# A change to a kernel

A Trainium2 kernel in raw Bass. Each change is traced through the code before it is run; then its result is given, and at the end why.

## The inputs

From the reference program:

~~~python
kernel_name = 'mk_early_fusion_d1_tok_img2048_r4_60660c'
~~~

The reference program's inputs, by name, type and shape:

~~~text
x: float32 [8, 192, 64, 2]
txt: float32 [8, 128, 512]
L0_tok_log_dt: float32 [192]
L0_tok_B_ri: float32 [192, 64, 2]
L0_tok_inv_A_real: float32 [192, 64]
L0_tok_A_imag: float32 [192, 64]
L0_attn_Wq: float32 [512, 512]
L0_attn_Wk: float32 [128, 512]
L0_attn_Wv: float32 [128, 512]
L0_attn_Wo: float32 [512, 512]
L0_attn_bo: float32 [512]
L0_ffn_w_gate: float32 [2048, 512]
L0_ffn_w_up: float32 [2048, 512]
L0_ffn_w_down: float32 [512, 2048]
~~~

## The kernel

This version passes the check below. Parts that the changes do not touch are left out, as marked.

~~~python
import math
from contextlib import ExitStack
import concourse.bass as bass
from concourse import mybir
F32 = mybir.dt.float32
BF16 = mybir.dt.bfloat16
I32 = mybir.dt.int32
ACT = mybir.ActivationFunctionType
ALU = mybir.AluOpType
AX = mybir.AxisListType
NB = 8
NH = 192
NS = 64
L = 512
TXT = 128
SEQ = NH + TXT
# ... lines 17 to 21 left out
        self.eng, self.sem, self.n, self.base = eng, sem, 0, 0
# ... lines 23 to 31 left out
    def sb(self, name, shape, dt=F32):
        return self.ctx.enter_context(self.nc.sbuf_tensor(self.phase + name, shape, dt))
# ... lines 34 to 37 left out
def identities(nc, P):
    m = Mem(nc)
    with m.ctx:
        s = m.sem("id_step")
        with nc.Block() as block:
            @block.gpsimd
            def _(pool):
                nc.gpsimd.memset(P["ident"][:], 0.0).then_inc(s, 1)
# ... lines 46 to 49 left out
                nc.gpsimd.tensor_copy(P["identb"][:], P["ident"][:]).then_inc(s, 1)
# ... lines 51 to 59 left out
def ssm_phase(nc, I, P):
# ... lines 61 to 66 left out
    with m.ctx:
# ... lines 68 to 129 left out
        with nc.Block() as block:
            @block.sync
            def _(sp):
                sp.dma_start(dt[:], I["log_dt"].partition_broadcast(128)).then_inc(ld, 16)
                for q, name in enumerate(("inv_A", "A_imag")):
                    for d in range(2):
                        sp.dma_start(pA[:, q, :, d, :], I[name].rearrange("(k p) n -> p k n", p=HP)).then_inc(ld, 16)
                sp.dma_start(pB[:], I["B_ri"].rearrange("(k p) n r -> p k (n r)", p=HP)).then_inc(ld, 16)
                sp.dma_start(xs, I["x"].rearrange("c h n r -> (c h) (n r)").rearrange("(t p) f -> p t f", p=128)
                             ).then_inc(ldx, 16)
                sp.dma_start(stg[:, 0:4, :], I["Wq"].rearrange("(t p) f -> p t f", p=128)).then_inc(s_aw[0], 16)
                sp.dma_start(stg[:, 4, :], I["Wk"]).then_inc(s_aw[0], 16)
                sp.dma_start(stg[:, 5, :], I["Wv"]).then_inc(s_aw[0], 16)
                sp.dma_start(stg[:, 6:10, :], I["Wo"].rearrange("(t p) f -> p t f", p=128)).then_inc(s_aw[1], 16)
                for n in range(12):
                    if n == 1:
                        sp.wait_ge(s_at, 10)
                    if n == 8:
                        sp.wait_ge(s_tab, 1)
                        sp.dma_start(P["TX"], I["txt"].rearrange("c p l -> p c l")).then_inc(s_txt, 16)
                    if n >= 4:
                        sp.wait_ge(s_abs, n - 3)
                    sp.dma_start(stg[:, 4 * slot(n):4 * slot(n) + 4, :], weights_piece(I, n)).then_inc(s_wl[slot(n)], 16)
                sp.wait_ge(s_txt, 16)
            @block.gpsimd
            def _(pool):
# ... lines 156 to 158 left out
                with pool.Fori(0, NK) as k:
                    for u in range(2):
                        pool.wait_ge(s_k, k * 2 + u + 1)
                        for hh in range(HH):
                            h = bass.ds(k * 2 * KSTEP + u * KSTEP + hh * HP, KSTEP)
                            for v in range(2):
                                nc.gpsimd.tensor_tensor(
                                    fac[2 + v][:, u, hh, :].rearrange("p (h i j) -> p h i j", h=KSTEP, i=NI),
                                    tb[:, v, 0, h, :].unsqueeze(3).to_broadcast([128, KSTEP, NI, 8]),
                                    tb[:, v, 1, h, :].unsqueeze(2).to_broadcast([128, KSTEP, NI, 8]), ALU.mult).then_inc(s_fu, 1)
            @block.vector
            def _(dve):
# ... lines 171 to 255 left out
                def factors(k, u):
                        dve.wait_ge(s_k, k * 2 + u + 1)
                        for hh in range(HH):
                            h = bass.ds(k * 2 * KSTEP + u * KSTEP + hh * HP, KSTEP)
                            for v, G in enumerate((GA, GB)):
                                tt(fac[v][:, u, hh, :].rearrange("p (h c a) -> p h c a", h=KSTEP, c=NB),
                                   CD[:, v, :].rearrange("p (c h) -> p h c", c=NB)[:, h, :].unsqueeze(3).to_broadcast([128, KSTEP, NB, NA]),
                                   G[:, h, :].unsqueeze(2).to_broadcast([128, KSTEP, NB, NA]), ALU.mult).then_inc(s_fl, 1)
# ... lines 264 to 278 left out
            def _(act):
# ... lines 280 to 282 left out
                for j in range(2):
                    act.wait_ge(s_tp, j + 1)
                    nc.scalar.copy(prm[:, 2 * j:2 * j + 2, :], PS[j][:, 0:2 * NH].rearrange("p (q h) -> p q h", q=2)).then_inc(s_prm, 1)
# ... lines 286 to 342 left out
            def _(pe):
                T = nc.tensor.transpose
# ... lines 345 to 385 left out
                for q in range(16):
                    if q >= 8:
                        pe.wait_ge(s_h0[q % 2], (q - 8) // 2 + 1)
                    for b in range(4):
                        ins = T(PS[q % 8][0:HP, 128 * b:128 * b + 128], KC[:, :, 4 * q + b], P["ident"][:])
                    ins.then_inc(s_tr, 1)
class Count:
    def __init__(self, m, name, n):
        self.sem, self.n = m.sem(name), n
    def this(self, b, k=None):
        return (b + 1) * self.n + (self.n if k is None else k)
    def last(self, b, k=None):
        return b * self.n + (self.n if k is None else k)
# ... lines 399 to 402 left out
            for c in counts:
                dve.sem_inc(c.sem, c.n)
# ... lines 405 to 412 stand in the diff
    KSTACK = ((0, 48, 0), (48, 80, 0), (80, 96, 0))
    GH = 2 * GRP
    NT = GH * SEQ // 128
    m = Mem(nc, "attention_")
    with m.ctx:
        at = [0]
        def carve(*shape):
            n = math.prod(shape)
            part = P["room"][:, at[0]:at[0] + n]
            at[0] += n
            names = "abc"[:len(shape)]
# ... lines 424 to 430 stand in the diff
        qp = m.sb("qp", [128, NP + 1, 3, SEQ], BF16)
        rr = m.sb("rr", [128, SEQ])
        qs = [m.sb(f"qs{p}", [KR + 2, GH, SEQ], BF16) for p in range(NP)]
        qsf = [q[:].rearrange("k h t -> k (h t)") for q in qs]
        ks = [m.sb(f"ks{i}", [KR + 2, KVH, SEQ], BF16) for i in range(2)]
        mx = [m.sb(f"mx{i}", [128, NT]) for i in range(2)]
        n1 = [m.sb(f"n1_{i}", [NT, 128], BF16) for i in range(2)]
# ... lines 438 to 443 stand in the diff
        PJ = m.ps("PJ", [128, 512])
        MT = OA[0:NT, 384:512]
# ... lines 446 to 448 left out
        qb = [t[:].rearrange("p c t -> p (c t)").bitcast(BF16)[:, 0:2048] for t in aT]
# ... lines 450 to 456 left out
        rsg, nbg = [t[:].rearrange("p (g c) -> p g c", c=NB) for t in (rs, nb)]
        mvg = mv[:].rearrange("p (g c) v -> p g c v", c=NB)
# ... lines 459 to 475 left out
        s_q = m.sem("quantised")
        s_t = m.sem("transposed")
# ... lines 478 to 484 stand in the diff
        c_vp, c_v = C("values_projected", 1), C("values_copied", 1)
        c_qd = each("parts_stored", 16, NP + 1)
        c_kl, c_ql = C("key_stack_loaded", 48), each("query_stack_loaded", 48)
        c_m, c_mr = C("scores_rows", NT * NP), C("maxima", NT * NP)
        c_mt, c_nm, c_sh = C("maxima_transposed", NP), C("shifts_split", 2 * NP), each("shifts_loaded", 32)
        c_s, c_e = C("scores", 10 * NP), C("exps", 10 * NP)
        c_av, c_oe = C("values_weighted", 8), C("outputs_copied", 8)
# ... lines 492 to 500 stand in the diff
            step(0, 0, lambda d: 0 <= d < NB)
            with eng.Fori(0, (NB - 4) // 2) as i:
                for u in range(2):
                    step(i * 2 + 1 + u, 1 - u, lambda d: True)
            for b in range(NB - 3, NB + 1):
                step(b, b % 2, lambda d: 0 <= b + d < NB)
        def wait_moved(eng, c, b, p, before=0):
# ... lines 508 to 511 left out
        with nc.Block() as block:
            @block.sync
            def _(sp):
# ... lines 515 to 531 stand in the diff
                        wait(sp, c_kl, c_kl.last(b))
                    else:
                        wait(sp, c_ql[n - 1], c_ql[n - 1].last(b))
                    sp.dma_start(D_["parts"][n].rearrange("s x t -> x s t"), qp[:, n, :, :]).then_inc(c_qd[n].sem, 16)
                def load_queries(b, p):
                    wait(sp, c_s, c_s.last(b, 10 * p + 10))
                    wait(sp, c_qd[p + 1], c_qd[p + 1].this(b))
                    src = D_["parts"][p + 1].rearrange("s (e h) t -> s e (h t)", e=D)
                    for r0, r1, part in QSTACK:
                        k = (r1 - r0) // D
                        sp.dma_start(qsf[p][r0:r1, :], src[part:part + 1].to_broadcast([k, D, GH * SEQ])).then_inc(c_ql[p].sem, 16)
                def load_keys(b, par):
                    wait(sp, c_s, c_s.last(b, 0))
                    wait(sp, c_qd[0], c_qd[0].this(b))
# ... lines 546 to 548 left out
                def load_shifts(b, p):
                    wait(sp, c_nm, c_nm.this(b, 2 * p + 2))
                    for n, part in enumerate((n1, n2)):
                        if n:
                            wait(sp, c_an, c_an.last(b, p + 1))
                        sp.dma_start(qsf[p][KR + n:KR + n + 1, :].rearrange("o (t x) -> o t x", x=128), part[p % 2][:]).then_inc(c_sh[p].sem, 16)
                def store_outputs(b, p):
                    wait(sp, c_oe, c_oe.this(b, 2 * p + 2))
                    wait_moved(sp, c_ol, b, p, 2)
                    wait_moved(sp, c_ul, b, p, 2)
                    sp.dma_start(D_["outs"][p].rearrange("g x t -> x g t"), os_[p % 2][:]).then_inc(c_os[p % 2].sem, 16)
                def load_outputs(b, par, p, last):
                    if last:
                        wait(sp, c_an, c_an.this(b, p - 1))
                    wait_moved(sp, c_os, b, p)
                    src = D_["outs"][p].rearrange("g (j r) t -> g j r t", j=GRP)
                    sp.dma_start(sn[p % 2], src[:, :, D:2 * D, :]).then_inc(c_ul[p % 2].sem, 16)
                    sp.dma_start(aT[par][:, p, :], src[:, :, 0:D, :]).then_inc(c_ol[p % 2].sem, 16)
                def step(b, par, has):
                    for p in range(NP):
# ... lines 569 to 581 left out
                        if has(-1 if p == 0 else 0):
                            store_outputs(*((b - 1, 3) if p == 0 else (b, p - 1)))
                        if p == 0 and has(1):
# ... lines 585 to 596 stand in the diff
                for c in counts:
                    sp.sem_inc(c.sem, c.n)
                store_parts(0, 0)
# ... lines 600 to 606 left out
                load_x(1)
                load_queries(0, 2)
                load_shifts(0, 0)
# ... lines 610 to 615 stand in the diff
                def rows(b, par, p, i):
                    if i == 0:
                        wait(pe, c_ql[p], c_ql[p].this(b))
                        if p == 0:
                            wait(pe, c_kl, c_kl.this(b))
                    for k in range(2):
                        t = 2 * i + k
                        wait(pe, c_mr, c_mr.this(b, NT * p + t - 1))
                        mm(R[:, k, 0:SEQ], qsf[p][0:KR, 128 * t:128 * t + 128], ks[par][0:KR, 2 * p + t // 10, :], start=True, stop=True).then_inc(c_m.sem, 1)
                def transpose_maxima(b, p):
                    wait(pe, c_mr, c_mr.this(b, NT * p + NT))
                    wait(pe, c_oe, c_oe.this(b, 2 * p - 4))
                    nc.tensor.transpose(MT, mx[p % 2][:], P["ident"][:]).then_inc(c_mt.sem, 1)
                def scores(b, par, p, unit):
                    kind, u = unit // 2, unit % 2
                    n = 10 * p + unit
                    if unit == 0:
                        wait(pe, c_sh[p], c_sh[p].this(b))
                    wait(pe, c_e, c_e.this(b, n - 1))
                    for h in range(2):
                        for gp in ((kind // 2,) if kind < 4 else (0, 1)):
                            g = 2 * p + gp
                            c0, cn = CH[kind % 2] if kind < 4 else CH[2]
                            o = ST[n % 2][:, h, 0:SEQ] if kind < 4 else ST[n % 2][64 * gp:64 * gp + 64, h, 0:SEQ]
                            ins = mm(o, ks[par][:, g, c0:c0 + cn], qs[p][:, GRP * gp + 2 * u + h, :], start=True, stop=True)
                    ins.then_inc(c_s.sem, 1)
                def weighted(b, par, p, gp, ch, behind_shifts):
                    g = 2 * p + gp
                    if ch == 0:
                        wait(pe, c_oe, c_oe.this(b, g))
# ... lines 646 to 649 left out
                    if ch < 2:
                        wait(pe, c_e, c_e.this(b, 10 * p + (10 if ch else 4 * gp + 2)))
                    for j in range(GRP):
                        if ch < 2:
                            mm(OA[32 * j:32 * j + 32, 0:SEQ], vt[par][:, ch, g, :], pr[p % 2][:, 2 * gp + ch, j, :], start=(ch == 0), stop=False)
                        else:
                            ins = mm(OA[32 * j:32 * j + 32, 0:SEQ], vt[par][64 * gp:64 * gp + 64, 2, g, :],
                                     pr[p % 2][64 * gp:64 * gp + 64, 4, j, :], start=False, stop=True)
                    if ch == 2:
                        ins.then_inc(c_av.sem, 1)
                def transpose_x(b, c, has_before):
                    if c == 0:
                        wait(pe, c_x, c_x.this(b))
                        if has_before:
# ... lines 664 to 673 stand in the diff
                        else:
                            wait(pe, c_r1, c_r1.this(b, n))
# ... lines 676 to 707 stand in the diff
                        bm, parm, pm, km = group(b, par, p, 1)
# ... lines 709 to 715 stand in the diff
                        for unit in range(10):
                            if has(kr):
                                rows(br, parr, pr_, unit)
# ... lines 719 to 722 left out
                            if p == 0:
                                if unit == 0:
                                    T(0)
                                elif unit == 1:
                                    W(0, 0), W(0, 1), T(1)
                                elif unit == 2:
                                    W(0, 2), T(2)
                                elif unit == 3:
                                    T(3)
                                elif unit == 4:
                                    W(1, 0), Q(0, 0)
                                elif unit == 5:
                                    Q(0, 1), Q(0, 2), Q(0, 3)
                                elif unit == 6:
                                    W(1, 1), W(1, 2)
                                elif unit == 7:
                                    Q(1, 0), Q(1, 1)
                                elif unit == 8:
                                    Q(1, 2), Q(1, 3)
                            elif p < 3:
                                if unit == 0:
                                    Q(p + 1, 0)
                                elif unit == 1:
                                    W(0, 0), W(0, 1)
                                elif unit == 2:
                                    W(0, 2), Q(p + 1, 1)
                                elif unit == 3:
                                    Q(p + 1, 2)
                                elif unit == 4:
                                    Q(p + 1, 3)
                                elif unit == 5:
# ... lines 754 to 761 stand in the diff
                                elif unit == 1:
                                    W(0, 0), W(0, 1)
                                elif unit == 2:
                                    W(0, 2), Q(4, 1)
                                elif unit == 3:
                                    Q(4, 2), Q(4, 3)
# ... lines 768 to 774 stand in the diff
                                    O(2, 0), O(2, 1)
                                elif unit == 9:
                                    O(2, 2), O(2, 3)
# ... lines 778 to 783 left out
                            ins = nc.tensor.transpose(PT[n % 2][:, 512 * c + 128 * t:512 * c + 128 * t + 128],
                                                      qb[n % 2][:, 512 * t + 128 * c:512 * t + 128 * c + 128], P["identb"][:])
                    ins.then_inc(s_t, 1)
# ... lines 787 to 800 stand in the diff
                for p in range(2):
                    for unit in range(10):
                        rows(0, 0, p, unit)
                        if p == 1 and unit == 0:
                            transpose_maxima(0, 0)
                        if unit < 4:
                            project(0, 3 + p, unit)
                        if (p, unit) in ((0, 2), (0, 5), (0, 8), (1, 5)):
                            piece({2: 4, 5: 5, 8: 6}[unit] if p == 0 else 7)
                pe.wait_ge(s_e, 8)
                batches(pe, step)
            @block.scalar
# ... lines 813 to 819 stand in the diff
                    nc.scalar.copy(qp[:, n, 0, :], PJ[:, 0:SEQ]).then_inc(c_q1.sem, 1)
                def part2(b, n):
                    wait(act, c_r1, c_r1.this(b, n + 1))
                    nc.scalar.copy(qp[:, n, 1, :], rr[:]).then_inc(c_q2.sem, 1)
                def values(b, par):
                    wait(act, c_vp, c_vp.this(b))
                    nc.scalar.copy(vt[par][:, :, :, 0:16], PJ[:, 0:384].rearrange("p (s g d) -> p s g d", s=3, g=KVH)).then_inc(c_v.sem, 1)
                def copy_outputs(b, p, gp):
                    if gp == 0:
                        wait_moved(act, c_os, b, p, 1)
                    wait(act, c_av, c_av.this(b, 2 * p + gp + 1))
                    nc.scalar.copy(os_[p % 2][:, gp, :], OA[:, 0:SEQ]).then_inc(c_oe.sem, 1)
                def step(b, par, has):
                    for p in range(NP):
                        bw, parw, pw, kw = group(b, par, p, -1)
                        O = lambda gp: has(kw) and copy_outputs(bw, pw, gp)
                        T = lambda c: has(1) and copy_x(b + 1, c)
                        A1 = lambda n: has(1) and part1(b + 1, n)
                        A2 = lambda n: has(1) and part2(b + 1, n)
                        for unit in range(10):
                            n = 10 * p + unit
                            if has(0):
                                if unit == 0:
                                    wait(act, c_av, c_av.last(b, 6 + 2 * p) if p < 2 else c_av.this(b, 2 * (p - 1)))
                                wait(act, c_s, c_s.this(b, n + 1))
                                nc.scalar.activation(pr[p % 2][:, unit // 2, 2 * (unit % 2):2 * (unit % 2) + 2, :],
                                                     ST[n % 2][:, :, 0:SEQ], ACT.Exp).then_inc(c_e.sem, 1)
# ... lines 847 to 879 left out
                def load_piece(n):
                    if n >= SLOTS:
                        act.wait_ge(s_q, n - SLOTS + 1)
                    act.dma_start(stg[:, n % SLOTS, :].rearrange("p (i f) -> p i f", i=4), weights_piece(I, n)).then_inc(s_ld[n % SLOTS], 16)
# ... lines 884 to 890 left out
                def normalise_rows(c):
                    for k in range(2):
                        n = NB * (k + 1) + c
                        nc.scalar.activation(H0[:, NB * k + c, :], H0[:, NB * k + c, :], ACT.Identity,
                                             scale=rs[0:96, n:n + 1], bias=nb[0:96, n:n + 1]).then_inc(s_nr, 1)
                    act.wait_ge(s_nr, NB - 1 + 2 * c)
                    act.dma_start(xhd[c, 0:NH, :].rearrange("(k p) l -> p k l", p=96),
                                  H0.rearrange("p (k c) l -> p k c l", c=NB)[:, :, c, :]).then_inc(s_x1 if c == 1 else s_xo, 16)
                for n in range(SLOTS):
                    load_piece(n)
                for v in vt:
                    nc.scalar.activation(v[:, :, :, 16:32], P["ident"][:, 0:1].unsqueeze(2).unsqueeze(3).to_broadcast([128, 3, KVH, 16]),
                                         ACT.Copy, scale=0.0, bias=1.0)
                act.wait_ge(s_tot, 1)
                nc.scalar.activation(P["acc"][:, 0, 0:1], P["cst"][:, 2:3], ACT.Exp)
                for c in range(4):
                    copy_x(0, c)
                act.wait_ge(s_inv, 1)
                round_piece(0)
                part1(0, 0)
                part2(0, 0)
                round_piece(1)
# ... lines 913 to 926 left out
                for c in range(4, NB):
                    normalise_text(c)
                act.wait_ge(s_nr, 7)
                act.dma_start(xhd[1:, NH:, :].rearrange("c p l -> p c l"), TX[:, 1:, :]).then_inc(s_x1, 16)
# ... lines 931 to 949 left out
                act.wait_ge(s_xo, 16 * (NB - 2))
                batches(act, step)
            @block.gpsimd
            def _(pool):
                tt = nc.gpsimd.tensor_tensor
                def part3(b, n):
                    wait(pool, c_q2, c_q2.this(b, n + 1))
                    tt(qp[:, n, 2, :], rr[:], qp[:, n, 1, :], ALU.subtract).then_inc(c_q3.sem, 1)
# ... lines 958 to 964 stand in the diff
                        if has(1):
                            part3(b + 1, p + 1 if p else 0)
# ... lines 967 to 970 left out
                def rstd(g):
                    pool.wait_ge(s_var, g + 1)
                    v, r = GROUPS[g](mvg[:, :, :, 1]), GROUPS[g](rsg)
                    nc.gpsimd.tensor_scalar(r, v, LN_EPS, None, ALU.add).then_inc(s_ve, 1)
                    pool.wait_ge(s_ve, g + 1)
                    tt(r, r, GROUPS[g](mh[:].rearrange("p (g c) -> p g c", c=NB)), ALU.pow).then_inc(s_rs, 1)
# ... lines 977 to 987 left out
            def _(dve):
                tt = nc.vector.tensor_tensor
                def rest1(b, n):
                    wait(dve, c_q1, c_q1.this(b, n + 1))
                    wait(dve, c_q3, c_q3.this(b, n))
                    tt(rr[:], PJ[:, 0:SEQ], qp[:, n, 0, :], ALU.subtract).then_inc(c_r1.sem, 1)
                def maximum(b, p, i):
                    if i == 0:
                        wait(dve, c_mt, c_mt.this(b, p - 1) if p >= 2 else c_mt.last(b, p + 3))
                    for t in range(2 * i, 2 * i + 2):
                        wait(dve, c_m, c_m.this(b, NT * p + t + 1))
                        nc.vector.reduce_max(mx[p % 2][:, t:t + 1], R[:, t % 2, 0:SEQ], axis=AX.X).then_inc(c_mr.sem, 1)
                def shifts(b, p):
                    wait(dve, c_mt, c_mt.this(b, p + 1))
                    wait(dve, c_sh[(p - 2) % NP], c_sh[(p - 2) % NP].this(b) if p >= 2 else c_sh[p + 2].last(b))
# ... lines 1003 to 1006 left out
                def invert(b, p, k):
                    if k == 0:
                        wait_moved(dve, c_ul, b, p)
                    part = sn[p % 2][:, 80 * k:80 * k + 80]
# ... lines 1011 to 1022 stand in the diff
                        bm, parm, pm, km = group(b, par, p, 1)
                        bo, paro, po, ko = group(b, par, p, -2)
                        for unit in range(10):
# ... lines 1026 to 1029 left out
                            if has(1) and (p, unit) in ((0, 6), (1, 5), (2, 5), (3, 4)):
                                rest1(b + 1, (0, 2, 3, 4)[p])
                            if unit >= 6 and has(ko):
# ... lines 1033 to 1042 stand in the diff
                    for t in ts:
                        pt = 128 if t < NB else 96
                        ins = nc.vector.bn_aggr(mv[0:pt, t, :], st[0:pt, t, :])
# ... lines 1046 to 1062 left out
                moments(NB)
                moments(2 * NB)
                dve.wait_ge(s_bn, 3)
                aggregate((0, NB, 2 * NB))
                aggregate(range(1, NB))
                dve.wait_ge(s_pm, 1)
                nc.vector.tensor_scalar(P["ws"][:], OA[:, 0:3], 1.0 / (2048 * 512), LN_EPS, ALU.mult, ALU.add).then_inc(s_ws, 1)
                dve.wait_ge(s_ws, 1)
                nc.vector.reciprocal(P["inv"][:], P["ws"][:]).then_inc(s_inv, 1)
                dve.wait_ge(s_rs, 1)
                for k in range(3):
                    t = (NB, 2 * NB, 0)[k]
# ... lines 1075 to 1081 stand in the diff
                    moments(t)
                nc.vector.memset(ks[0][KR:KR + 2, :, :], 1.0)
                rest1(0, 0)
# ... lines 1085 to 1123 left out
def ffn_phase(nc, I, P, h1d, out):
    NTI, HID = NB * SEQ // 128, 2048
    m = Mem(nc, "ffn_")
    with m.ctx:
        two = lambda name, shape, dt=F32: [m.sb(f"{name}{i}", shape, dt) for i in range(2)]
# ... lines 1129 to 1154 left out
        C = lambda name, n: Count(m, name, n)
# ... lines 1156 to 1176 left out
        with nc.Block() as block:
            @block.sync
            def _(sp):
                def step(t, half, par, has):
                    if has(2):
                        if has(0):
                            sp.wait_ge(c_xq.sem, c_xq.this(t))
                        sp.dma_start(ha[par][:], h1d[bass.ds((t + 2) * 128, 128), :]).then_inc(ca[par].sem, 16)
                        if not has(1):
                            sp.dma_start(bo[:], I["bo"].partition_broadcast(128)).then_inc(s_bo, 16)
                    if has(1) and not has(0):
                        for r in range(4):
                            sp.dma_start(stg[:, r, :].rearrange("p (i f) -> p i f", i=4), weights_piece(I, 8 + r)).then_inc(s_ld[r], 16)
                    if has(0):
                        if has(-2):
                            sp.wait_ge(c_o.sem, c_o.this(t - 2))
                        sp.dma_start(hf[par][:], h1d[bass.ds(t * 128, 128), :]).then_inc(cf[par].sem, 16)
                    if has(-2):
                        if not has(0):
                            sp.wait_ge(c_o.sem, c_o.this(t - 2))
                        sp.dma_start(out[bass.ds((t - 2) * 128, 128), :], oo[par][:]).then_inc(co[par].sem, 16)
# ... lines 1198 to 1201 left out
            def _(pool):
                nc.gpsimd.memset(mh[:], -0.5)
                pool.wait_ge(s_bo, 16)
                def step(t, half, par, has):
                    if has(2):
                        s = lambda k: sc[par][:, k:k + 1]
                        pool.wait_ge(ca[par].sem, ca[par].this(half + 1))
                        nc.gpsimd.tensor_tensor(ha[par][:], ha[par][:], bo[:], ALU.add).then_inc(c_ab.sem, 1)
                    if has(0):
                        pool.wait_ge(cf[par].sem, cf[par].this(half))
                        nc.gpsimd.tensor_tensor(hf[par][:], hf[par][:], bo[:], ALU.add).then_inc(c_fb.sem, 1)
                    if has(2):
                        pool.wait_ge(c_ag.sem, c_ag.this(t + 2))
                        nc.gpsimd.tensor_tensor(s(VE), s(VAR), s(VE), ALU.add).then_inc(c_ve.sem, 1)
                        pool.wait_ge(c_ve.sem, c_ve.this(t + 2))
                        nc.gpsimd.tensor_tensor(s(RS), s(VE), mh[:], ALU.pow).then_inc(c_rs.sem, 1)
                        nc.gpsimd.tensor_tensor(hc[par][:], ha[par][:], s(MEAN).to_broadcast([128, L]), ALU.subtract).then_inc(c_ce.sem, 1)
                steps(pool, step)
            @block.tensor
            def _(pe):
                mm, T = nc.tensor.matmul, nc.tensor.transpose
                def gate_up(t, par, n):
                    pe.wait_ge(c_mu.sem, c_mu.this(t, n - 1) if n >= 2 else c_mu.last(t, n + 3))
# ... lines 1225 to 1228 left out
                def transpose_hidden(t, par, h):
                    pe.wait_ge(c_ht2.sem, c_ht2.this(t, h + 1))
                    pe.wait_ge(c_hc[h].sem, c_hc[h].last(t))
# ... lines 1232 to 1285 left out
            def _(act):
# ... lines 1287 to 1296 left out
                def copy_hidden(t, par, h):
                    act.wait_ge(c_htp.sem, c_htp.this(t, h + 1))
                    nc.scalar.copy(hqT[par][:, 8 * h:8 * h + 8, :], PH[h][:]).then_inc(c_hc[h].sem, 1)
# ... lines 1300 to 1320 left out
                def copy_down(r):
                    act.wait_ge(s_t, 2 * r + 2)
                    nc.scalar.copy(dT[:, 8:16, 128 * r:128 * r + 128], PH[1][:]).then_inc(s_e[1], 1)
# ... lines 1324 to 1327 left out
            def _(dve):
# ... lines 1329 to 1364 left out
                def step(t, half, par, has):
                    s = lambda k: sc[par][:, k:k + 1]
                    row_steps, rounding = normalise_steps(t + 1, 1 - par) if has(1) else (None, None)
                    for n in range(4):
# ... lines 1369 to 1382 left out
                        if has(-2) and n == 1:
                            dve.wait_ge(c_dn.sem, c_dn.this(t - 2))
                            dve.wait_ge(c_fb.sem, c_fb.this(t - 2))
                            dve.wait_ge(co[par].sem, co[par].last(half - 1))
                            stn(oo[par][:], PD[:], s(SHD), hf[par][:], ALU.mult, ALU.add).then_inc(c_o.sem, 1)
                    if has(0) and not has(-1):
                        copy_down(3)
                    if has(0):
# ... lines 1391 to 1393 left out
                        ts(s(SH), s(AM2), 1.0 / 127.0, LN_EPS, ALU.mult, ALU.add).then_inc(c_hch.sem, 1)
# ... lines 1395 to 1400 left out
def program(nc, I, out):
    P = {}
    h0d = nc.dram_tensor("h0_scratch", (NB, NH, L), F32, kind="Internal").ap()
    xhd = nc.dram_tensor("xh_scratch", (NB, SEQ, L), F32, kind="Internal").ap()
    h1d = nc.dram_tensor("h1_scratch", (NB * SEQ, L), F32, kind="Internal").ap()
    D_ = {"parts": [nc.dram_tensor(f"parts_scratch{n}", (3, 128, SEQ), BF16, kind="Internal").ap() for n in range(5)],
          "outs": [nc.dram_tensor(f"outs_scratch{p}", (2, 128, SEQ), F32, kind="Internal").ap() for p in range(4)]}
    m = Mem(nc)
    with m.ctx:
        P["ident"] = m.sb("ident", [128, 128])
# ... lines 1411 to 1445 left out
~~~

## The check

Each version is built for the chip and then run in the instruction-level simulator with its race detector on. The run must end, and the outputs must be finite and agree with the reference within bounds. A version can fail by a data race, a semaphore race, a deadlock, NaN or inf, wrong values, a read of memory that it has not written, or a refusal by the build. The simulator fills memory that was never written with NaN and refuses most reads of bytes that still belong to an earlier tile.

## Change 1, to the kernel above

~~~diff
--- before.py
+++ after.py
@@ -405,8 +405,9 @@
 def attention_phase(nc, I, P, h0d, xhd, D_, h1d):
     HEADS, KVH, D, GRP = 32, 8, 16, 4
     NP = KVH // 2
-    TOK = ((0, 96), (96, 96), (192, 128))
-    CH = ((0, 128), (192, 128), (128, 64))
+    CH = ((0, 128), (128, 128), (256, 64))
+    HEAD = 256
+    TAIL = SEQ - HEAD
     TERMS = 6
     KR = D * TERMS
     QSTACK = ((0, 48, 0), (48, 80, 1), (80, 96, 2))
@@ -424,7 +425,7 @@
             return part.rearrange(f"p ({' '.join(names)}) -> p {' '.join(names)}", **dict(zip(names, shape)))
         pr = [carve(5, GRP, SEQ), m.sb("pr1", [128, 5, GRP, SEQ])]
         os_ = [carve(2, SEQ) for _ in range(2)]
-        xT = m.sb("xT", [128, 4, SEQ])
+        xT = m.sb("xT", [128, 4, SEQ + TAIL])
         sn = [carve(SEQ) for _ in range(2)]
         vt = [m.sb(f"vt{i}", [128, 3, KVH, 32]) for i in range(2)]
         xb = m.sb("xb", [128, 3, L])
@@ -438,6 +439,7 @@
         n2 = [m.sb(f"n2_{i}", [NT, 128], BF16) for i in range(2)]
         aT = [m.sb(f"aT{i}", [128, 4, SEQ]) for i in range(2)]
         ho = m.sb("ho", [128, 3, L])
+        tl = m.sb("tl", [128, 4, 2 * TAIL])
         ST = [m.ps(f"ST{i}", [128, 2, 512]) for i in range(2)]
         R = m.ps("R", [128, 2, 512])
         OA = m.ps("OA", [128, 512])
@@ -478,7 +480,7 @@
         s_e = m.sem("copied")
         C = lambda name, n: Count(m, name, n)
         each = lambda name, n, k=NP: [C(f"{name}{i}", n) for i in range(k)]
-        c_x, c_r = C("x_loaded", 32), C("residual_loaded", 32)
+        c_x, c_r, c_rm = C("x_loaded", 48), C("residual_loaded", 32), C("tail_residual_loaded", 16)
         c_xp, c_xT = C("x_transposed", 4), C("x_copied", 4)
         c_pj = C("projected", 5)
         c_q1, c_r1, c_q2, c_q3 = C("part1", 5), C("rest1", 5), C("part2", 5), C("part3", 5)
@@ -492,9 +494,10 @@
         c_os, c_ol, c_ul = each("outputs_stored", 32, 2), each("outputs_loaded", 32, 2), each("sums_loaded", 32, 2)
         c_rc = C("sums_inverted", NP)
         c_an = C("attention_normalised", NP)
-        c_wo, c_h1, c_hs = C("out_projected", 3), C("h1_ready", 3), C("h1_stored", 32)
+        c_wo, c_h1, c_hs = C("out_projected", 2), C("h1_ready", 2), C("h1_stored", 32)
+        c_wm, c_hm, c_hsm = C("tails_projected", 1), C("tails_ready", 1), C("tails_stored", 16)
         counts = ([c_x, c_r, c_xp, c_xT, c_pj, c_q1, c_r1, c_q2, c_q3, c_vp, c_v, c_kl, c_m, c_mr, c_mt, c_nm, c_s, c_e, c_av,
-                          c_oe, c_rc, c_an, c_wo, c_h1, c_hs] + c_qd + c_ql + c_sh + c_os + c_ol + c_ul)
+                          c_oe, c_rc, c_an, c_wo, c_h1, c_hs, c_rm, c_wm, c_hm, c_hsm] + c_qd + c_ql + c_sh + c_os + c_ol + c_ul)
         def wait(eng, c, value):
             eng.wait_ge(c.sem, value)
         def batches(eng, step):
@@ -515,17 +518,24 @@
                 def load_x(b):
                     bb = bass.ds(b, 1)
                     wait(sp, c_xp, c_xp.last(b))
-                    sp.dma_start(xb[0:96, 0:2, :], xhd[bb, 0:NH, :].rearrange("o (k p) l -> (o p) k l", p=96)).then_inc(c_x.sem, 16)
-                    sp.dma_start(xb[:, 2, :], xhd[bb, NH:, :].rearrange("o p l -> (o p) l")).then_inc(c_x.sem, 16)
-                def load_residual(b):
+                    for part, t0, tn in ((0, 0, 128), (1, NH, 128), (2, 128, TAIL)):
+                        sp.dma_start(xb[0:tn, part, :], xhd[bb, t0:t0 + tn, :].rearrange("o p l -> (o p) l")).then_inc(c_x.sem, 16)
+                def load_residual(b, par):
                     bb = bass.ds(b, 1)
                     wait(sp, c_hs, c_hs.last(b))
-                    sp.dma_start(ho[0:96, 0:2, :], h0d[bb, :, :].rearrange("o (k p) l -> (o p) k l", p=96)).then_inc(c_r.sem, 16)
-                    sp.dma_start(ho[:, 2, :], I["txt"][bb, :, :].rearrange("o p l -> (o p) l")).then_inc(c_r.sem, 16)
+                    sp.dma_start(ho[:, 0, :], h0d[bb, 0:128, :].rearrange("o p l -> (o p) l")).then_inc(c_r.sem, 16)
+                    sp.dma_start(ho[:, 1, :], I["txt"][bb, :, :].rearrange("o p l -> (o p) l")).then_inc(c_r.sem, 16)
+                    if par == 0:
+                        wait(sp, c_hsm, c_hsm.last(b))
+                    sp.dma_start(ho[64 * par:64 * par + TAIL, 2, :], h0d[bb, 128:NH, :].rearrange("o p l -> (o p) l")).then_inc(c_rm.sem, 16)
+                def store_tails(b):
+                    wait(sp, c_hm, c_hm.this(b))
+                    for k in range(2):
+                        sp.dma_start(h1d[bass.ds((b - 1 + k) * SEQ + 128, TAIL), :], ho[64 * k:64 * k + TAIL, 2, :]).then_inc(c_hsm.sem, 16)
                 def store_h1(b):
-                    wait(sp, c_h1, c_h1.this(b))
-                    sp.dma_start(h1d[bass.ds(b * SEQ, NH), :].rearrange("(k p) l -> p k l", p=96), ho[0:96, 0:2, :]).then_inc(c_hs.sem, 16)
-                    sp.dma_start(h1d[bass.ds(b * SEQ + NH, TXT), :], ho[:, 2, :]).then_inc(c_hs.sem, 16)
+                    for k in range(2):
+                        wait(sp, c_h1, c_h1.this(b, k + 1))
+                        sp.dma_start(h1d[bass.ds(b * SEQ + NH * k, 128), :], ho[:, k, :]).then_inc(c_hs.sem, 16)
                 def store_parts(b, n):
                     wait(sp, c_q3, c_q3.this(b, n + 1))
                     if n == 0:
@@ -585,12 +595,14 @@
                             load_keys(b + 1, 1 - par)
                             store_parts(b + 1, 1)
                         if p == 0 and has(-1):
-                            load_residual(b - 1)
+                            load_residual(b - 1, 1 - par)
                         if p == 2 and has(2):
                             if not has(-1):
                                 sp.wait_ge(s_xo, 16 * (NB - 2))
                             load_x(b + 2)
                     if has(-1):
+                        if par == 0:
+                            store_tails(b - 1)
                         store_h1(b - 1)
                 for k in range(2):
                     sp.dma_start(h0d[:, 96 * k:96 * k + 96, :].rearrange("c p l -> p c l"), H0[:, 8 * k:8 * k + 8, :]).then_inc(s_ho, 16)
@@ -610,6 +622,7 @@
                 store_parts(0, 4)
                 batches(sp, step)
                 wait(sp, c_hs, c_hs.this(NB - 1))
+                wait(sp, c_hsm, c_hsm.this(NB - 1))
             @block.tensor
             def _(pe):
                 mm = nc.tensor.matmul
@@ -664,10 +677,19 @@
                             wait(pe, c_h1, c_h1.this(b - 3))
                     else:
                         wait(pe, c_xT, c_xT.this(b, c))
-                    for s, (t0, tn) in enumerate(TOK):
+                    for s, (t0, tn) in enumerate(CH):
                         ins = nc.tensor.transpose(PJ[:, t0:t0 + tn], xb[0:tn, s, 128 * c:128 * c + 128], P["ident"][0:tn, 0:tn])
                     ins.then_inc(c_xp.sem, 1)
-                def project(b, n, c, has_before=False):
+                def transpose_first(c):
+                    if c == 0:
+                        wait(pe, c_x, c_x.this(0))
+                    else:
+                        wait(pe, c_xT, c_xT.this(0, c))
+                    for part, p0, pn, t0 in ((0, 0, 96, 0), (1, 0, 32, 96), (1, 32, 32, 256), (1, 64, 32, 288), (2, 0, 128, 128)):
+                        ins = nc.tensor.transpose(PJ[:, t0:t0 + pn], xb[p0:p0 + pn, part, 128 * c:128 * c + 128],
+                                                  P["ident"][p0:p0 + pn, p0:p0 + pn])
+                    ins.then_inc(c_xp.sem, 1)
+                def project(b, n, c, par=0, has_before=False):
                     if c == 0:
                         if n == 0:
                             wait(pe, c_xT, c_xT.this(b))
@@ -676,32 +698,42 @@
                         if n == 3:
                             wait(pe, c_v, c_v.this(b))
                         if n == 4 and has_before:
-                            wait(pe, c_h1, c_h1.this(b - 2, 1))
+                            if par:
+                                wait(pe, c_h1, c_h1.this(b - 2, 1))
+                            else:
+                                wait(pe, c_hm, c_hm.this(b - 2))
                     w = P["wqT"][:, c, 128 * (n - 1):128 * n] if n else P["wkT"][:, c, :]
-                    ins = mm(PJ[:, 0:SEQ], w, xT[:, c, :], start=(c == 0), stop=(c == 3))
+                    ins = mm(PJ[:, 0:SEQ], w, xT[:, c, 0:SEQ], start=(c == 0), stop=(c == 3))
                     if c == 3:
                         ins.then_inc(c_pj.sem, 1)
                 def values(b, i):
-                    ch, p0 = ((0, 0), (1, 0), (2, 0), (2, 64))[i]
                     if i == 0:
                         wait(pe, c_r1, c_r1.this(b, 3))
-                    c0, cn = CH[ch]
                     for c in range(4):
-                        ins = mm(PJ[p0:p0 + cn, 128 * ch:128 * ch + 128], xT[:, c, c0:c0 + cn], P["wvT"][:, c, :], start=(c == 0), stop=(c == 3))
-                    if i == 3:
+                        ins = mm(PJ[:, 128 * i:128 * i + 128], xT[:, c, 128 * i:128 * i + 128], P["wvT"][:, c, :], start=(c == 0), stop=(c == 3))
+                    if i == 2:
                         ins.then_inc(c_vp.sem, 1)
-                def project_out(b, par, s, c, has_after):
-                    t0, tn = TOK[s]
+                def project_out(b, par, k, c, has_after):
+                    order = ("tails", 0, 1) if par else (0, 1)
+                    if k >= len(order):
+                        return
+                    tile = order[k]
                     if c == 0:
-                        if s == 0:
+                        if k == 0:
                             wait(pe, c_an, c_an.this(b))
+                        elif order[k - 1] == "tails":
+                            wait(pe, c_hm, c_hm.this(b))
                         else:
-                            wait(pe, c_h1, c_h1.this(b, s))
-                        if has_after and s < 2:
-                            wait(pe, c_r1, c_r1.this(b + 2, 4 + s))
-                    ins = mm(PJ[0:tn, :], aT[par][:, c, t0:t0 + tn], P["woT"][:, c, :], start=(c == 0), stop=(c == 3))
+                            wait(pe, c_h1, c_h1.this(b, 1))
+                        if has_after and k < 2:
+                            wait(pe, c_r1, c_r1.this(b + 2, 4 + k))
+                    tokens = tl[:, c, :] if tile == "tails" else aT[par][:, c, 128 * tile:128 * tile + 128]
+                    ins = mm(PJ[:], tokens, P["woT"][:, c, :], start=(c == 0), stop=(c == 3))
                     if c == 3:
-                        ins.then_inc(c_wo.sem, 1)
+                        if tile == "tails":
+                            ins.then_inc(c_wm.sem, 2)
+                        else:
+                            ins.then_inc(c_wo.sem, 1)
                 def step(b, par, has):
                     for p in range(NP):
                         br, parr, pr_, kr = group(b, par, p, 2)
@@ -709,7 +741,7 @@
                         bw, parw, pw, kw = group(b, par, p, -1)
                         W = lambda gp, ch: has(kw) and weighted(bw, parw, pw, gp, ch, has(km))
                         T = lambda c: has(1) and transpose_x(b + 1, c, has(-1))
-                        Q = lambda n, c: has(1) and project(b + 1, n, c, has(-1))
+                        Q = lambda n, c: has(1) and project(b + 1, n, c, par, has(-1))
                         V = lambda i: has(1) and values(b + 1, i)
                         O = lambda s, c: has(-1) and project_out(b - 1, 1 - par, s, c, has(1))
                         X = lambda: has(km) and transpose_maxima(bm, pm)
@@ -754,8 +786,10 @@
                                     W(1, 0), W(1, 1)
                                 elif unit == 6:
                                     W(1, 2)
-                                if unit >= 6:
-                                    V(unit - 6) if p == 1 else O(0, unit - 6)
+                                if p == 1 and unit >= 7:
+                                    V(unit - 7)
+                                elif p == 2 and unit >= 6:
+                                    O(0, unit - 6)
                             else:
                                 if unit == 0:
                                     Q(4, 0)
@@ -768,7 +802,11 @@
                                 elif unit == 4:
                                     W(1, 0), W(1, 1)
                                 elif unit == 5:
-                                    W(1, 2), O(1, 0), O(1, 1)
+                                    W(1, 2)
+                                    if par == 0:
+                                        O(1, 0), O(1, 1)
+                                elif par:
+                                    O(1, unit - 6)
                                 elif unit == 6:
                                     O(1, 2), O(1, 3)
                                 elif unit == 8:
@@ -787,14 +825,14 @@
                 pe.wait_ge(s_tot, 1)
                 mm(OA[:, 0:3], ones[:], tot[:], start=True, stop=True).then_inc(s_pm, 1)
                 for c in range(4):
-                    transpose_x(0, c, False)
+                    transpose_first(c)
                 for n in range(3):
                     if n == 2:
                         piece(0)
                     for c in range(4):
                         project(0, n, c)
                 piece(1)
-                for i in range(4):
+                for i in range(3):
                     values(0, i)
                 piece(2)
                 piece(3)
@@ -813,7 +851,9 @@
             def _(act):
                 def copy_x(b, c):
                     wait(act, c_xp, c_xp.this(b, c + 1))
-                    nc.scalar.copy(xT[:, c, :], PJ[:, 0:SEQ]).then_inc(c_xT.sem, 1)
+                    nc.scalar.copy(xT[:, c, 0:HEAD], PJ[:, 0:HEAD])
+                    nc.scalar.copy(xT[:, c, HEAD:].rearrange("p (k t) -> p k t", k=2),
+                                   PJ[:, HEAD:SEQ].unsqueeze(1).to_broadcast([128, 2, TAIL])).then_inc(c_xT.sem, 1)
                 def part1(b, n):
                     wait(act, c_qd[n], c_qd[n].last(b))
                     wait(act, c_pj, c_pj.this(b, n + 1))
@@ -958,7 +998,10 @@
                 def normalise(b, par, p):
                     wait_moved(pool, c_ol, b, p)
                     wait(pool, c_rc, c_rc.this(b, p + 1))
-                    tt(aT[par][:, p, :], aT[par][:, p, :], sn[p % 2], ALU.mult).then_inc(c_an.sem, 1)
+                    if par == 0 and p == 0:
+                        wait(pool, c_wm, c_wm.last(b))
+                    tt(aT[par][:, p, 0:HEAD], aT[par][:, p, 0:HEAD], sn[p % 2][:, 0:HEAD], ALU.mult)
+                    tt(tl[:, p, TAIL * par:TAIL * par + TAIL], aT[par][:, p, HEAD:], sn[p % 2][:, HEAD:], ALU.mult).then_inc(c_an.sem, 1)
                 def step(b, par, has):
                     for p in range(NP):
                         bo, paro, po, ko = group(b, par, p, -2)
@@ -1011,12 +1054,15 @@
                     ins = nc.vector.reciprocal(part, part)
                     if k == 3:
                         ins.then_inc(c_rc.sem, 1)
-                def add_residual(b, s):
-                    tn = TOK[s][1]
-                    if s == 0:
+                def add_residual(b, k):
+                    if k == 0:
                         wait(dve, c_r, c_r.this(b))
-                    wait(dve, c_wo, c_wo.this(b, s + 1))
-                    tt(ho[0:tn, s, :], PJ[0:tn, :], ho[0:tn, s, :], ALU.add).then_inc(c_h1.sem, 1)
+                    wait(dve, c_wo, c_wo.this(b, k + 1))
+                    tt(ho[:, k, :], PJ[:], ho[:, k, :], ALU.add).then_inc(c_h1.sem, 1)
+                def add_tails(b):
+                    wait(dve, c_rm, c_rm.this(b))
+                    wait(dve, c_wm, c_wm.this(b))
+                    tt(ho[:, 2, :], PJ[:], ho[:, 2, :], ALU.add).then_inc(c_hm.sem, 2)
                 def step(b, par, has):
                     for p in range(NP):
                         br, parr, pr_, kr = group(b, par, p, 2)
@@ -1033,10 +1079,12 @@
                                 invert(bo, po, unit - 6)
                             if p == 0 and unit == 9 and has(1):
                                 rest1(b + 1, 1)
-                            if p == 3 and unit == 7 and has(-1):
-                                add_residual(b - 1, 1)
-                        if p >= 2 and has(-1):
-                            add_residual(b - 1, 2 * p - 4)
+                            if p == 3 and unit == 7 and has(-1) and par == 0:
+                                add_residual(b - 1, 0)
+                        if p == 2 and has(-1):
+                            add_residual(b - 1, 0) if par else add_tails(b - 1)
+                        if p == 3 and has(-1):
+                            add_residual(b - 1, 1)
                 def moments(t):
                     nc.vector.bn_stats(st[0:96, t, :], H0[:, t - NB, :]).then_inc(s_bn, 1)
                 def aggregate(ts):
@@ -1075,7 +1123,7 @@
                     pt = 96 if t else 128
                     src = H0[:, t - NB, :] if t else TX[:, 0, :]
                     ins = nc.vector.tensor_scalar(xb[0:pt, k, :], src, mv[0:pt, t, 0:1], rs[0:pt, t:t + 1], ALU.subtract, ALU.mult)
-                ins.then_inc(c_x.sem, 32)
+                ins.then_inc(c_x.sem, 48)
                 offsets(1)
                 rest = [NB * (k + 1) + c for c in range(1, NB) for k in range(2)]
                 for t in rest[:9]:
~~~

### Trace

1. Hunks in order.
 - Constants: `TOK` goes; `CH` becomes (0,128),(128,128),(256,64); `HEAD` is 256 and `TAIL` is 64.
 - Buffers: `xT` widens to 384 columns; `tl` [128,4,128] is new.
 - Semaphores: `c_x` is 48 per batch; `c_rm`, `c_wm`, `c_hm`, `c_hsm` are new; `c_wo` and `c_h1` are 2 per batch.
 - SP: `load_x` uses three DMAs, `load_residual` takes a parity, `store_tails` is new, `store_h1` is split, and a final wait is added.
 - PE: `transpose_x` uses `CH`; `transpose_first` is new; `project`, `values`, `project_out` and the schedule of `V` and `O` change; all touch bank PJ.
 - ACT: `copy_x` makes two copies. Pool: `normalise` splits into `aT` head and `tl`. DVE: `add_residual` and `add_tails`, with a new schedule; the first `c_x` increment is 48.

2. Does the token reorder stay consistent? `load_x` puts rows 0..127 in part 0, text (192..319) in part 1, and rows 128..191 in part 2. `transpose_x` sends these to PJ columns 0, 128 and 256. Queries and keys both come from `xT[:, c, 0:SEQ]`, and the scores take keys at `CH`. Values chunk 2 multiplies `xT` columns 256..383, where `copy_x` laid the tail twice, so all 128 partitions of `vt` chunk 2 hold tail tokens, 64 per `gp`, as `weighted` reads them. Output: tile 0 goes to h1d row b*320, tile 1 to b*320+192, and tails to b*320+128. The residual rows agree. No printed line applies a position or mask after projection, so the permutation is neutral.

3. First batch: DVE writes `xb` in the old layout: part 0 is rows 0..95, part 1 is rows 96..191, part 2 is text. `transpose_first` maps part 0 to columns 0..95, part 1 rows 0..31 to 96..127, rows 32..63 to 256, rows 64..95 to 288, and text to 128. All 320 columns are written exactly once. Rows 96..127 of parts 0 and 1 are not read. The wait is `c_x.this(0)` = 96; the initial 48 plus DVE's 48 gives 96. The identity slice starts on the same partition as each data slice.

4. Can those transposes collide? Row starts 0, 32 and 64 with K=32 are separate row tiles, issued back to back into one PJ bank, and each output spans all 128 partitions. The Trainium skill's PSUM page says different row tiles must not write one bank × quadrant at the same time, and that software must order them; no semaphore stands between these three. They write disjoint columns, so a program-order view of PE sees no overlap, and the TensorE page says matmuls start and complete in program order, though nearly together across row tiles. This is an open hazard on silicon. Whether the check's detector covers two writes from the same engine is not settled by the printed lines.

5. Counts of the pair semaphores. Each begins at n. `c_wm`: starts at 1, odd batch 1 adds 2, giving 3; `this(1)`=3. Batch 3 gives 5=`this(3)`; batch 7 gives 9=`this(7)`. `c_hm` is identical. `c_hsm`: 16, plus 32 per pair; `last(2)`=48 is met after pair 0/1; the final `this(7)`=144=16+4·32. `c_rm`: `this(1)`=48=16+two loads, so full completion of both DMAs is the only thing awaited.

6. `ho` slot 2: batch 0 (step 1) waits `c_hsm.last(0)`=16 and fills partitions 0..63; batch 1 (step 2) fills 64..127. `add_tails(1)` reads all 128. `load_residual(2,0)` in step 3 waits for 48, i.e. both stores issued at the end of step 2. The later odd load sits behind that wait on SP. Slots 0 and 1 are guarded by `c_hs.last`. This closes.

7. PE order in PJ, step 2 (par 0, previous batch 1, order tails, 0, 1). O(0) at p=2 units 6..9 waits `c_an.this(1)` and `c_r1.this(3,4)` (n=3 read out). DVE runs `add_tails(1)` after p=2. Q(4) at p=3 waits `c_hm.this(1)`. O(1) at units 5 and 6 waits `c_hm` and `c_r1.this(3,5)`, supplied by `rest1` at p=3 unit 4. DVE adds tile 0 at unit 7; O(2) at units 8 and 9 waits `c_h1.this(1,1)`; the last add follows p=3. The next `transpose_x` waits `c_h1.this` of that batch.
 Step 3 (par 1, batch 2, order 0, 1): O(0) at p=2, the add after it, Q(4) waits `c_h1.this(2,1)`, O(1,0..3) at units 6..9, the add after p=3. `elif par` takes units 6..9, so the later branches are not reached. Each tile gets c=0..3 once.

8. First and last trips: step 0 has no batch -1. Step 1 projects batch 0. Step 8 has par 0 and batch 7, runs tails, 0, 1, and SP runs `store_tails(7)` and `store_h1(7)`. `transpose_x` at b=1 asks for `c_h1.this(-2+0)`-type values no larger than the initial count.

9. Could Pool's new wait deadlock? `normalise(2,0,0)` belongs to step 2, p=2, by group -2, and needs `c_wm`=3 from O(0) at p=2 units 6..9. That O needs `c_an.this(1)`, whose last member `normalise(1,1,3)` is at p=1, earlier on Pool. It also needs `rest1(3,3)`, at DVE p=2 unit 5. In Pool's step, `part3` for that p is printed ahead of left-out lines 967 to 970, and n=4's part belongs to p=3. PE therefore reaches O without `normalise(2,0,0)`. No cycle is seen.

10. Is `tl` guarded? Half 0 for batch 2 is written after `c_wm`=3, when the tails of 0 and 1 are read; half 1 for batch 3 comes later on Pool. PE reads after `c_an.this` of the odd batch. The head multiplication carries no increment, but the GPSIMD page says each core starts the next instruction only after its own share, and the second instruction completes when all eight cores do, so `c_an` covers both. The first `copy_x` copy is covered by ScalarE's strict FIFO and the second copy's increment. All operands on Pool are SBUF; ACT and DVE read PJ, which is legal, and DVE takes only one PSUM input per add.

11. `aT` overwrite: batch 3's load follows its weighted outputs in PE order, in step 3, after step 2's project_out of batch 1. This closes as ordered by `c_av`, `c_oe` and `c_os`.

12. Values: three groups in one PJ bank run one after another, so a later `start` clears bits only of finished groups. The old p=1 unit 6 slot vanishes; V(0..2) run at units 7..9, after `c_r1.this(b,3)`. Count 1 of `c_vp` comes at i==2. This closes. SBUF growth is 3 KiB per partition; the total cannot be formed from the printed lines.

13. Weighing: counts, loops and buffer reuse close. The riskiest new access is `transpose_first`'s three row tiles in PJ, closed only by TensorE's queue order and disjoint columns. The forecast is a pass, with a PSUM bank conflict as the main alternative.

Verdict before the run: it passes the check (chance of passing: 69 in 100).

### Result

The version failed with a data race.

~~~text
PsumBankConflict: PSUM bank conflict (core 0): PE WRITE(attention_PJ) and the earlier PE WRITE(attention_PJ) both use PSUM bank 7, partitions 0-31, and nothing orders them: the earlier instruction is PE instruction #907 and engine PE is only synchronized with PE instructions through #905. PSUM collision: two Tensor Engine matmuls from different row tiles (stationary operands at SBUF partitions 0 and 32, tiling mode 32x128) write the same PSUM bank quadrant (partitions 0-127 and 0-127) without ordering. The PE array runs different row tiles of one tiling mode concurrently; on trn2 this is NRT error 1004 (PSUM_COLLISION) at 4 or more fp32 columns per matmul and silently wrong sums at 1-2 columns.
Prior Instruction I-1972 :  PE Matmult out=[dt.float32@attention_PJ_set+96:[[512, 128], [1, 32]]] in=[dt.float32@ident_set:[[128, 32], [1, 32]], dt.float32@attention_xb_set+512:[[1536, 32], [1, 128]]] start_tensor_calc=True stop_tensor_calc=True is_transpose=True tile_size=(32, 128) tile_position=(0, 0) 
Current Instruction I-1973 :  PE Matmult out=[dt.float32@attention_PJ_set+256:[[512, 128], [1, 32]]] in=[dt.float32@ident_set+4128:[[128, 32], [1, 32]], dt.float32@attention_xb_set+49664:[[1536, 32], [1, 128]]] start_tensor_calc=True stop_tensor_calc=True is_transpose=True tile_size=(32, 128) tile_position=(32, 0) 
~~~

## Trying a fix

Step 4 found this fault. I-1972 reads `attention_xb` from row 0 and I-1973 from row 32; they write PJ columns 96 and 256, and the row-64 transpose would follow. A repair must keep all these reads in one row tile: 96 rows, with identity columns selecting tokens.

~~~diff
--- before.py
+++ after.py
@@ -686,7 +686,7 @@
                     else:
                         wait(pe, c_xT, c_xT.this(0, c))
-                    for part, p0, pn, t0 in ((0, 0, 96, 0), (1, 0, 32, 96), (1, 32, 32, 256), (1, 64, 32, 288), (2, 0, 128, 128)):
-                        ins = nc.tensor.transpose(PJ[:, t0:t0 + pn], xb[p0:p0 + pn, part, 128 * c:128 * c + 128],
-                                                  P["ident"][p0:p0 + pn, p0:p0 + pn])
+                    for part, rows_in, p0, pn, t0 in ((0, 96, 0, 96, 0), (1, 96, 0, 32, 96), (1, 96, 32, 64, 256), (2, 128, 0, 128, 128)):
+                        ins = mm(PJ[:, t0:t0 + pn], xb[0:rows_in, part, 128 * c:128 * c + 128],
+                                 P["ident"][0:rows_in, p0:p0 + pn], start=True, stop=True)
                     ins.then_inc(c_xp.sem, 1)
                 def project(b, n, c, par=0, has_before=False):
~~~

Every operand now starts at partition 0 and spans 96 or 128 rows, so no second row tile writes PJ. The outputs cover columns 0..95, 96..127, 256..319 and 128..255 once, and `c_xp` still rises once per `c`. No space is added. Plain float32 products with the identity replace transposes, a small rounding risk. A larger risk is a fault in the later batches that this early conflict hid, such as an ordering of `tl` or `ho`. Chance of passing: 79 in 100.

The patched version passed the check.

The run confirms that, with the four identity products reading from partition 0, the check finds no conflict in PJ and accepts the values; it was not run on a chip. The patch cures the fault and keeps the new token layout, giving up transpose mode in `transpose_first`. "A repair must keep all these reads in one row tile" is too strong: semaphore waits between the pieces could also order them.

## Why change 1 failed

The deciding rule is on the Trainium skill's PSUM page: different row tiles must not write one bank × quadrant at the same time, and software must order them. Disjoint columns do not help, since the unit is bank × quadrant. Before the change `transpose_x` served the first batch too, with `TOK`: its slices `xb[0:tn, s, ...]` all began at partition 0, so there was no second row tile. A chip would be harmed too: at 32 columns the page gives error 1004; this kernel was not run there.

The trace in hindsight. Step 4 found the instructions and the rule, then left the matter open: "Whether the check's detector covers two writes from the same engine is not settled by the printed lines." Step 13 then took it as "closed only by TensorE's queue order and disjoint columns". The doubt about the detector was fair, since the check names data races among its faults but says nothing of PSUM banks; the run's message settles it. Step 13's closing, and the verdict that rests on it, are refuted by the rule that step 4 itself cites. The TensorE page shows matmuls of different row tiles starting about 4 ns apart, so completion in order does not stop the overlap. The tuple's starts 0, 32, 64 and the missing wait were enough. The patched version passed with the rest of the change as it was.

Step 8 is wrong that `transpose_x` at b=1 asks for a value of `c_h1`: the wait `c_h1.this(b - 3)` stands under `has_before`, which is false there, so it does not wait on `c_h1` at all. Nothing fails by this.

To carry over. When a transpose or matmul is split into pieces that run as different row tiles of one tiling mode, as the 32-row pieces at partitions 0, 32 and 64 do here, check that no two of them, neighbours or not, write one PSUM bank and quadrant without being ordered, for example by a semaphore wait; disjoint columns and PE program order do not separate them.
